# Start-up order: staging buffers for the weight split, first two image loads, and the waits of the engines before the first image

A Trainium2 kernel in raw Bass, reviewed for correctness before it was run.

## The reference

~~~python
import numpy as np
import jax
import jax.numpy as jnp
def _softmax(x, axis=-1):
    return jax.nn.softmax(x, axis=axis)
def _gelu(x):
    return jax.nn.gelu(x, approximate=True)
def _silu(x):
    return jax.nn.silu(x)
def _sigmoid(x):
    return jax.nn.sigmoid(x)
def _layernorm(x, axis=-1, eps=1e-5):
    m = jnp.mean(x, axis=axis, keepdims=True)
    v = jnp.var(x, axis=axis, keepdims=True)
    return (x - m) / jnp.sqrt(v + eps)
def _scatter_add(tgt, idx, src, axis=0):
    return tgt.at[idx].add(src)
def _segment_sum(src, seg, n):
    return jax.ops.segment_sum(src, seg, n)
kernel_name = 'mk_conv_preact_d2_conv_nchw512_33f758'
def setup_inputs(seed: int = 0):
    np.random.seed(seed)
    _w = jnp.asarray
    def _rec_inputs():
        import jax
        import jax.numpy as jnp
        _gk = jax.random.key(seed)
        x = -0.000125 + 0.9999 * jax.random.normal(jax.random.fold_in(_gk, 1), (16, 512, 64, 64), jnp.float32)
        return x
    x = _rec_inputs()
    def _L0_conv_setup():
        import jax, jax.numpy as jnp
        import numpy as np
        KERNEL_SIZE = 5
        EPS = 1e-06
        def spatial_descriptor(x, k):
            b, c, h, w = x.shape
            p = k // 2
            xp = jnp.pad(x, ((0, 0), (0, 0), (p, p), (p, p)))
            corrs = [jnp.sum(x * jax.lax.dynamic_slice(xp, (0, 0, di, dj), (b, c, h, w)), axis=1) for di in range(k) for dj in range(k)]
            return jnp.stack(corrs, axis=1)
        key = jax.random.key(seed)
        k1, k2 = jax.random.split(key)
        b, c, h, w = (16, 512, 64, 64)
        hidden = 512
        input_dim = c + KERNEL_SIZE * KERNEL_SIZE
        x = jax.random.normal(k1, (b, c, h, w), dtype=jnp.float32)
        W = jax.random.normal(k2, (hidden, input_dim), dtype=jnp.float32) * (1.0 / np.sqrt(input_dim))
        bias = jnp.zeros((hidden,), dtype=jnp.float32)
        return {'x': x, 'W': W, 'bias': bias}
    _L0_conv_all = _L0_conv_setup()
    _L0_conv_in = {k: v for k, v in _L0_conv_all.items() if k in ('W', 'bias', )}
    del _L0_conv_all
    def _L1_conv_setup():
        import jax, jax.numpy as jnp
        import numpy as np
        KERNELS = (1, 3, 5, 7, 9, 11, 13)
        def _maxpool_same(x, k):
            if k == 1:
                return x
            return jax.lax.reduce_window(x, -jnp.inf, jax.lax.max, window_dimensions=(1, 1, k, k), window_strides=(1, 1, 1, 1), padding='SAME')
        key = jax.random.key(seed)
        k_x, k_w1, k_b1, k_w2, k_b2 = jax.random.split(key, 5)
        b, c, h, w = (8, 512, 64, 64)
        c16 = c // 16
        x = jax.random.normal(k_x, (b, c, h, w), dtype=jnp.float32)
        w1 = jax.random.normal(k_w1, (c16, c), dtype=jnp.float32) * (1.0 / np.sqrt(c))
        b1 = jax.random.normal(k_b1, (c16,), dtype=jnp.float32) * 0.1
        w2 = jax.random.normal(k_w2, (c, c16), dtype=jnp.float32) * (1.0 / np.sqrt(c16))
        b2 = jax.random.uniform(k_b2, (c,), dtype=jnp.float32, minval=0.0, maxval=6.0)
        return {'x': x, 'w1': w1, 'b1': b1, 'w2': w2, 'b2': b2}
    _L1_conv_all = _L1_conv_setup()
    _L1_conv_in = {k: v for k, v in _L1_conv_all.items() if k in ('w1', 'b1', 'w2', 'b2', )}
    del _L1_conv_all
    return {
        "x": x,
        "L0_conv_W": _L0_conv_in["W"],
        "L0_conv_bias": _L0_conv_in["bias"],
        "L1_conv_w1": _L1_conv_in["w1"],
        "L1_conv_b1": _L1_conv_in["b1"],
        "L1_conv_w2": _L1_conv_in["w2"],
        "L1_conv_b2": _L1_conv_in["b2"],
    }
def reference(x, L0_conv_W, L0_conv_bias, L1_conv_w1, L1_conv_b1, L1_conv_w2, L1_conv_b2):
    import jax
    import jax.numpy as jnp
    def _L0_conv_ref(x, W, bias):
        import jax, jax.numpy as jnp
        import numpy as np
        KERNEL_SIZE = 5
        EPS = 1e-06
        def spatial_descriptor(x, k):
            b, c, h, w = x.shape
            p = k // 2
            xp = jnp.pad(x, ((0, 0), (0, 0), (p, p), (p, p)))
            corrs = [jnp.sum(x * jax.lax.dynamic_slice(xp, (0, 0, di, dj), (b, c, h, w)), axis=1) for di in range(k) for dj in range(k)]
            return jnp.stack(corrs, axis=1)
        k = KERNEL_SIZE
        gs = spatial_descriptor(x, k)
        norm = jnp.sqrt(jnp.sum(gs * gs, axis=1, keepdims=True) + EPS)
        gs = gs / norm
        feat = jnp.concatenate([x, gs], axis=1)
        out = jnp.einsum('bchw,oc->bohw', feat, W) + bias[None, :, None, None]
        return jax.nn.relu(out)
    def _L1_conv_ref(x, w1, b1, w2, b2):
        import jax, jax.numpy as jnp
        import numpy as np
        KERNELS = (1, 3, 5, 7, 9, 11, 13)
        def _maxpool_same(x, k):
            if k == 1:
                return x
            return jax.lax.reduce_window(x, -jnp.inf, jax.lax.max, window_dimensions=(1, 1, k, k), window_strides=(1, 1, 1, 1), padding='SAME')
        b, c, h, w = x.shape
        n_k = len(KERNELS)
        gap = jnp.mean(x, axis=(2, 3))
        hmid = jax.nn.relu(jnp.einsum('bc,ec->be', gap, w1) + b1)
        score = jnp.einsum('be,ce->bc', hmid, w2) + b2
        s = jax.nn.relu(score)
        q_s = jnp.clip(jnp.floor(jax.lax.stop_gradient(s)), 0, n_k - 2).astype(jnp.int32)
        q_b = q_s + 1
        pools = jnp.stack([_maxpool_same(x, k) for k in KERNELS], axis=2)
        s_out = jnp.take_along_axis(pools, q_s[:, :, None, None, None], axis=2)[:, :, 0]
        b_out = jnp.take_along_axis(pools, q_b[:, :, None, None, None], axis=2)[:, :, 0]
        frac_b = (s - q_s.astype(s.dtype))[:, :, None, None]
        frac_s = (q_b.astype(s.dtype) - s)[:, :, None, None]
        return frac_b * b_out + frac_s * s_out + x
    def _gn(v, G=32, eps=1e-5):
        B_, C_, H_, W_ = v.shape
        g = v.reshape(B_, G, C_ // G, H_, W_)
        m = jnp.mean(g, axis=(2, 3, 4), keepdims=True)
        s = jnp.var(g, axis=(2, 3, 4), keepdims=True)
        return ((g - m) / jnp.sqrt(s + eps)).reshape(v.shape)
    def _ln_c(v, eps=1e-6):
        m = jnp.mean(v, axis=1, keepdims=True)
        s = jnp.var(v, axis=1, keepdims=True)
        return (v - m) / jnp.sqrt(s + eps)
    def _ln_t(v, eps=1e-5):
        m = jnp.mean(v, axis=-1, keepdims=True)
        s = jnp.var(v, axis=-1, keepdims=True)
        return (v - m) / jnp.sqrt(s + eps)
    def _to_tokens(v):
        B_, C_, H_, W_ = v.shape
        return v.reshape(B_, C_, H_ * W_).transpose(0, 2, 1)
    def _from_tokens(t, like):
        B_, C_, H_, W_ = like.shape
        return t.transpose(0, 2, 1).reshape(B_, C_, H_, W_)
    x = x + _L0_conv_ref(_gn(x), L0_conv_W, L0_conv_bias)
    x = x + _L1_conv_ref(_gn(x), L1_conv_w1, L1_conv_b1, L1_conv_w2, L1_conv_b2)
    return x
_drawn_inputs = setup_inputs
def setup_inputs(seed=0):
    import zlib
    import numpy as np
    out = dict(_drawn_inputs(seed))
    spreads = {'L0_conv_bias': (0.0, 0.1)}
    factors = {'L1_conv_w1': 7.04, 'L1_conv_b1': 3.854}
    for name, (base, spread) in spreads.items():
        noise = np.random.default_rng([zlib.crc32(name.encode()), seed]).standard_normal(out[name].shape)
        drawn = base * np.exp(spread * noise) if base else spread * noise
        out[name] = jnp.asarray(drawn.astype(out[name].dtype))
    for name, factor in factors.items():
        out[name] = (out[name] * factor).astype(out[name].dtype)
    return out
~~~

## The kernel before

This version passed the check below.

Parts that the change does not touch are left out, as marked.

~~~python
import numpy as np
from contextlib import ExitStack
import concourse.bass as bass
from concourse import mybir
P = 128
C, H, W = 512, 64, 64
PIX = H * W
CT = C // P
ROWS = 8
CH = H // ROWS
CW = ROWS * W
NB = H // 2
PAIRS = ROWS // 2
PRING = 2 * PAIRS
AFTER, SAME, BEFORE = range(3)
KS = 5
D = KS * KS
CG = 16
HID = 32
NCLS = 6
SC = 64.0
EPS = 1e-5
EPS_D = 1e-6
RING = 4
LOWEST = -3.4028234663852886e38
PADY = 2
PADR = 6
REC = 4
MAGIC = 1.5 * 2.0 ** 23
BUFS = 4
TURN = 12
REP = 3 * 32
QUADS = 4
QW = CW // QUADS
def const_arrays():
    p = np.arange(P)
    band = (np.abs(p[:, None] % W - p[None, :] % W) <= KS // 2).astype(np.float32)
    pick = np.zeros((P, 3, 2, QUADS, 32), np.float32)
    for role in range(3):
# ... lines 40 to 50 left out
    ones = np.ones((P, P), np.float32)
    return np.concatenate([band, pick.reshape(P, -1), ssum, gavg, ident, before, ones], axis=1)
CONST_W = P + 3 * 2 * QUADS * 32 + P + 4 * P
def turned_rows():
# ... lines 55 to 61 left out
def build(nc, x, wt, wturn, bias, w1t, b1, w2t, b2, consts, out):
    fp32, fp16, i32 = mybir.dt.float32, mybir.dt.float16, mybir.dt.int32
    ALU, ACT, AX = mybir.AluOpType, mybir.ActivationFunctionType, mybir.AxisListType
    B = x.shape[0]
    NC = B * CT
    NPL = NC * P
    NT = -(-(NC + NCLS - 1) // BUFS) * BUFS
    COLS = min(8, NC // 2)
    assert NT % TURN == 0 and B >= 4 and (B - 2) % 7 == 0 and NC % (2 * COLS) == 0
    nc.disable_value_cache = True
    x_v = x.rearrange("b (t p) h w -> b p t (h w)", p=P)
    wturn_v = wturn.rearrange("a (b n) -> (a b) n", n=C)[0:64, :].rearrange("(m q) n -> m (q n)", q=2)
    out_rows = out.rearrange("b c h w -> (b c) (h w)")
    y_dram = nc.dram_tensor("y_planes", [NPL, PIX], fp32, kind="Internal").ap()
    y_v = y_dram.rearrange("(b t p) n -> b p t n", t=CT, p=P)
    wide_dram = nc.dram_tensor("wide_planes", [NPL, PIX], fp32, kind="Internal").ap()
    wide_v = wide_dram.rearrange("(b t p) n -> b p t n", t=CT, p=P)
    no_out = nc.dram_tensor("no_out", [NT, REC], fp32, kind="Internal").ap()
    rec_dram = nc.dram_tensor("plane_records", [NPL, REC], fp32, kind="Internal").ap()
    ctx = ExitStack()
    with ctx:
        def sem(name):
            return ctx.enter_context(nc.semaphore(name))
        def sb(name, shape, dt):
            return ctx.enter_context(nc.sbuf_tensor(name, shape, dt))
        cst = sb("cst", [P, CONST_W], fp32)
        o = 0
        band = cst[:, o:o + P]; o += P
        pick = cst[:, o:o + 6 * QUADS * 32].rearrange("p (r e t m) -> p r e t m", r=3, e=2, t=QUADS)
        o += 6 * QUADS * 32
# ... lines 92 to 101 left out
        aggx = sb("aggx", [P, CT, 2], fp32)
        aggy = sb("aggy", [P, CT, 2], fp32)
        ymv = sb("ymv", [P, B * CT * 2], fp32)
        gm = sb("gm", [P, CT], fp32)
        gd = sb("gd", [P, CT], fp32)
        grs = sb("grs", [P, CT], fp32)
        gbias = sb("gbias", [P, CT], fp32)
        grstd = sb("grstd", [P, CT], fp32)
        ARENA = 50944
        arena = sb("arena", [P, ARENA], fp32)
        pos = [0]
        def take(n):
            pos[0] += n
            assert pos[0] <= ARENA
            return arena[:, pos[0] - n:pos[0]]
        take(2 * CT * PIX)
        gh = take(CT * RING * CW // 2).bitcast(fp16).rearrange("p (t n) -> p t n", t=CT)
        gl = take(CT * RING * CW // 2).bitcast(fp16).rearrange("p (t n) -> p t n", t=CT)
        g32 = take(2 * CW).rearrange("p (s n) -> p s n", s=2)
        bq_off = pos[0]
        bq_at = [0, PAIRS * P, 2 * PAIRS * P]
        bq_all = take(2 * PAIRS * P + PRING * P)
        bq = [bq_all[:, 0:PAIRS * P], bq_all[:, PAIRS * P:2 * PAIRS * P], bq_all[:, 2 * PAIRS * P:]]
        sq = take(QW)
        fn = take(QW)
        fh = take(QW).bitcast(fp16).rearrange("p (s n) -> p s n", s=2)
        fl = take(QW).bitcast(fp16).rearrange("p (s n) -> p s n", s=2)
        tpair = take(CW).bitcast(fp16).rearrange("p (s n) -> p s n", s=2)
        pairs_f = take(CT * ROWS * (W // 2 + 1))
        pairs_m = pairs_f.rearrange("p (t h w) -> p t h w", t=CT, h=ROWS)
        relu = pairs_f[:, 0:2 * CW].rearrange("p (s n) -> p s n", s=2)
        wide_f = take(CT * CW)
        wide = wide_f.rearrange("p (t h w) -> p t h w", t=CT, h=ROWS)
        wh = take(CT * C // 2).bitcast(fp16).rearrange("p (t n) -> p t n", t=CT)
        wl = take(CT * C // 2).bitcast(fp16).rearrange("p (t n) -> p t n", t=CT)
        wd = take(2 * C // 2).bitcast(fp16)
        stage_w = arena[:, CT * PIX:CT * PIX + CT * C].rearrange("p (t n) -> p t n", t=CT)
        stage_d = arena[:, CT * PIX + CT * C:CT * PIX + (CT + 2) * C]
        def xs_quarter(par, q):
            return arena[:, bass.ds(par * (CT * PIX), CT * PIX)]\
                .rearrange("p (t n) -> p t n", t=CT)[:, :, q * (PIX // 4):(q + 1) * (PIX // 4)]
        v = lambda n: take(n)
        pos[0] = (B - 2) % 2 * CT * PIX
        w1_sb = v(CT * HID).rearrange("p (t e) -> p t e", t=CT)
        w2_sb = v(C)
        b1_sb = v(1)
        b2_sb = v(CT)
        pos[0] = 2 * CT * PIX
        sm, sd, sa, sr, scc, sgap = (v(NC) for _ in range(6))
        score, cls, fs, fb, tmp = (v(NC) for _ in range(5))
        hid = v(B)
        onehot = v(NCLS * NC)
        incl = v(NCLS * NC)
        rank = v(NCLS * NC)
        zeros = v(NC)
        tiles, tincl, tbase, tb128 = (v(NCLS) for _ in range(4))
        slot, slot_hi, slot_lo = (v(NC) for _ in range(3))
        plane_i = v(NC).bitcast(i32)
        plane_f = v(NC)
        lane_i = v(P).bitcast(i32)
        lane = v(P)
        at_lane = v(2 * COLS * P).rearrange("p (s j n) -> p s j n", s=2, j=COLS)
        at_tile = v(2 * COLS * NT).rearrange("p (s j n) -> p s j n", s=2, j=COLS)
        empty = v(NT)
        tnum_i = v(NT).bitcast(i32)
        tnum = v(NT)
        sel, unsel = (v(NT) for _ in range(2))
        not_first = v(1)
        tcls = v(NT)
        recs = v(NC * REC).rearrange("p (n e) -> p n e", e=REC)
        assert pos[0] <= 2 * CT * PIX + CT * RING * CW
        pos[0] = 0
        bufs = v(BUFS * PIX).rearrange("p (b n) -> p b n", b=BUFS)
        source = v(2 * (H + 2 * PADY) * W).rearrange("p (s h w) -> p s h w", s=2, w=W)
        hbuf_f = v((H + 2 * PADR) * W)
        hbuf = hbuf_f.rearrange("p (h w) -> p h w", w=W)
        small_f = v(2 * H * (W + 2))
        small = small_f.rearrange("p (s h w) -> p s h w", s=2, h=H)
        big = v(2 * PIX).rearrange("p (s n) -> p s n", s=2)
        half_m = v(36 * W)
        ids = v(NT)
        ids_i = v(NT).bitcast(i32)
        recs_in = v(BUFS * REC).rearrange("p (b e) -> p b e", e=REC)
        diag = v(2 * 2 * P).rearrange("p (s k n) -> p s k n", s=2, k=2)
        cls_i = v(NT).bitcast(i32)
        src_ids = v(NT).bitcast(i32)
        psum = ctx.enter_context(nc.psum_tensor("psum", [P, 8, 512], fp32))
        GRAM0, BANK_A, BANK_N = 4, 6, 7
        s_const = sem("s_const")
        s_wd_in = sem("s_wd_in")
        s_wsplit = sem("s_wsplit")
        x_loaded = [sem(f"x_loaded{q}") for q in range(4)]
        y_stored = [sem(f"y_stored{q}") for q in range(4)]
        s_xagg = sem("s_xagg")
        s_gavg = sem("s_gavg")
        s_gsq = sem("s_gsq")
        s_vchain = sem("s_vchain")
        s_carry_a = sem("s_carry_a")
        s_gh = sem("s_gh")
        s_gl = sem("s_gl")
        s_chunk_used = sem("s_chunk_used")
        s_gram = sem("s_gram")
        s_masked = sem("s_masked")
        s_turned = sem("s_turned")
        s_after = sem("s_after")
        s_pick = sem("s_pick")
        s_sq = sem("s_sq")
        s_norm = sem("s_norm")
        s_root = sem("s_root")
        s_rinv = sem("s_rinv")
        s_fn = sem("s_fn")
        s_th = sem("s_th")
        s_t = sem("s_t")
        grouped = [sem(f"grouped{h}") for h in range(2)]
        s_conv = sem("s_conv")
        s_relu = sem("s_relu")
        s_added = sem("s_added")
        s_y = sem("s_y")
        s_pairs = sem("s_pairs")
        s_middle = sem("s_middle")
        s_wide = sem("s_wide")
        s_order = sem("s_order")
        wide_stored = sem("wide_stored")
        s_ymv = sem("s_ymv")
        s_yagg = sem("s_yagg")
        s_newton = sem("s_newton")
# ... lines 228 to 237 left out
        s_rec = sem("s_rec")
        s_recs_clear = sem("s_recs_clear")
        s_onehot = sem("s_onehot")
        s_at = sem("s_at")
        s_placed = sem("s_placed")
        s_pads = sem("s_pads")
        gathered = [sem(f"gathered{b}") for b in range(BUFS)]
        sourced = [sem(f"sourced{b}") for b in range(2)]
        written = [sem(f"written{b}") for b in range(BUFS)]
        s_rows = sem("s_rows")
        s_own = sem("s_own")
        s_pool = sem("s_pool")
        s_diag = sem("s_diag")
        s_mix = sem("s_mix")
        s_first = sem("s_first")
        s_opened = sem("s_opened")
        s_res = sem("s_res")
        block = ctx.enter_context(nc.Block())
        GROUPED = 3 * QUADS * 16
        STATS_CHAIN = 7
        STATS_AT = 4
        def xs(ct, lo, n, par):
            return arena[:, bass.ds(par * (CT * PIX) + (ct * PIX + lo), n)]
        def classed(a):
            return a.rearrange("p (k s) -> p s k", k=8)
        def by_column(a):
            return a.rearrange("p (s k) -> p s k", k=8)
        def gram_parts(t):
            parts, row = [], 2 * t
            while row < min(2 * t + 4, H):
                end = min(2 * t + 4, H, (row // (RING * ROWS) + 1) * RING * ROWS)
                parts.append(((row - 2 * t) * W, (row % (RING * ROWS)) * W, (end - row) * W))
                row = end
            return parts
        @block.sync
        def _(sp):
            sp.dma_start(cst[:, :], consts[:, :]).then_inc(s_const, 16)
            sp.dma_start(bias_sb[:, :], bias.rearrange("(t p) -> p t", p=P),
                         allow_slow_non_contiguous=True).then_inc(s_const, 16)
            for q in range(4):
                sp.dma_start(xs_quarter(0, q), x_v[0, :, :, q * 1024:(q + 1) * 1024]).then_inc(x_loaded[q], 16)
                if q == 0:
                    sp.dma_start(stage_w, wt[0:C, :].rearrange("(t p) n -> p t n", p=P)).then_inc(s_const, 16)
                if q == 1:
                    for rep in range(3):
                        sp.dma_start(stage_d[32 * rep:32 * rep + 32, :], wturn_v).then_inc(s_wd_in, 16)
            sp.wait_ge(s_wsplit, 6)
            sp.wait_ge(s_vchain, 1)
            for q in range(4):
                sp.dma_start(xs_quarter(1, q), x_v[1, :, :, q * 1024:(q + 1) * 1024]).then_inc(x_loaded[q], 16)
            def regroup(i, c):
                n, half = i * CH + c, c % 2
                sp.wait_ge(s_th, n + 1)
                if not (isinstance(i, int) and i == 0 and c < 2):
                    sp.wait_ge(s_conv, (n - 1) * CT)
                for rep, src in ((0, fh), (1, fh), (2, fl)):
                    if rep == 2:
                        sp.wait_ge(s_t, n + 1)
                    for t in range(QUADS):
                        sp.dma_start(tpair[32 * rep:32 * rep + 32, half, t * QW:(t + 1) * QW],
                                     src[32 * t:32 * t + 32, half, :]).then_inc(grouped[half], 16)
            def store(i, q):
                sp.wait_ge(s_y, i * (CH * CT) + (q + 1) * 2 * CT)
                sp.dma_start(y_v[bass.ds(i, 1), :, :, q * 1024:(q + 1) * 1024].rearrange("b p t n -> p (b t) n"),
                             xs_quarter(i % 2, q)).then_inc(y_stored[q], 16)
            def store_wide(i, c):
                sp.wait_ge(s_wide, i * CH + c + 1)
                sp.dma_start(wide_v[bass.ds(i, 1), :, :, c * CW:(c + 1) * CW].rearrange("b p t n -> p (b t) n"),
                             wide_f.rearrange("p (t n) -> p t n", t=CT)).then_inc(wide_stored, 16)
            def load(i, q):
                sp.wait_ge(s_wide, i * CH + 2 * q + 2)
                sp.sem_inc(s_order, 1)
                sp.wait_ge(y_stored[q], (i + 1) * 16)
                sp.dma_start(xs_quarter(i % 2, q),
                             x_v[bass.ds(i + 2, 1), :, :, q * 1024:(q + 1) * 1024].rearrange("b p t n -> p (b t) n"))\
                  .then_inc(x_loaded[q], 16)
            def image(i, prev=True, load_prev=True, load_own=True):
                for c in range(CH):
                    if c >= 2:
                        store_wide(i, c - 2)
                    elif prev:
                        store_wide(i - 1, CH + c - 2)
                    regroup(i, c)
                    if c == 0 and prev:
                        store(i - 1, 3)
                    if c % 2 == 0 and c:
# ... lines 324 to 459 left out
        def _(act):
            def group_root(k):
                act.wait_ge(s_gavg, 2 * k + 2)
                act.activation(grs[:, :], psum[:, BANK_N, CT:2 * CT], ACT.Sqrt, bias=epsg[:, :]).then_inc(s_gsq, 1)
            def normalise(i, c, cts=range(CT), first=False):
                n0 = (i * CH + c) * CT
# ... lines 466 to 484 left out
                    pass
                else:
                    act.wait_ge(s_added, n - 1)
                act.activation(relu[:, o % 2, :], psum[:, o, :], ACT.Relu, bias=bias_sb[:, o:o + 1],
                               scale=1.0 / (SC * SC)).then_inc(s_relu, 1)
            def after(i, c):
                act.wait_ge(s_turned, i * CH + c + 1)
                n = (PAIRS - 1) * P if c == CH - 1 else PAIRS * P
                act.activation(bq[AFTER][:, 0:n], psum[:, BANK_N, 0:n], ACT.Copy).then_inc(s_after, 1)
            def image(i, last):
                for c in range(CH):
                    n = i * CH + c
                    first = isinstance(n, int) and n == 0
                    ahead = (i, c + 3) if c + 3 < CH else None if last else (i + 1, c + 3 - CH)
                    soon = ahead and c + 3 != CH
                    if soon:
                        normalise(*ahead, cts=(0, 1), first=first)
                    act.wait_ge(s_pick, n + 1)
                    act.activation(sq, psum[:, BANK_A, 0:QW], ACT.Square).then_inc(s_sq, 1)
                    if soon:
                        normalise(*ahead, cts=(2,))
                    act.wait_ge(s_norm, n + 1)
                    act.activation(sq, psum[:, BANK_N, 0:QW], ACT.Sqrt, bias=epsd[:, :]).then_inc(s_root, 1)
                    if not first:
                        for o in range(CT):
                            conv_out(n - 1, o)
                    if ahead and not soon:
                        normalise(*ahead, cts=(0, 1))
                    if c + 1 < CH:
                        after(i, c + 1)
                    elif not last:
                        after(i + 1, 0)
                    if ahead:
                        normalise(*ahead, cts=(3,) if soon else (2, 3))
                    if c == STATS_AT and not last:
                        group_root(i + 1)
            act.wait_ge(s_wsplit, 1)
            group_root(0)
            for c in range(3):
                normalise(0, c, first=True)
            after(0, 0)
            image(0, False)
            if B > 2:
                with act.Fori(1, B - 1) as i:
                    image(i, False)
            image(B - 1, True)
            for o in range(CT):
                conv_out(B * CH - 1, o)
            act.wait_ge(s_smm, 2)
            act.activation(sr, psum[:, 1, 0:NC], ACT.Sqrt, bias=epsg[:, :]).then_inc(s_sroot, 1)
            def diagonals(t, u):
                s = u % 2
                act.wait_ge(gathered[u], turns_done(t, u))
                if not (isinstance(t, int) and t < 2):
                    act.wait_ge(s_res, (t - 1) * 8)
                for k in range(2):
                    ins = act.activation(diag[:, s, k, :], ident, ACT.Copy, scale=recs_in[:, u, k + 1:k + 2])
                ins.then_inc(s_diag, 1)
            def first_terms(t, u):
                if not (isinstance(t, int) and t == 0):
                    act.wait_ge(s_res, t * 8)
                with act.If(class_of(t) < NCLS):
                    for b in range(8):
                        act.activation(psum[:, b, :], bufs[:, u, b * CW:(b + 1) * CW], ACT.Identity,
                                       bias=recs_in[:, u, 3:4], scale=recs_in[:, u, 0:1]).then_inc(s_first, 1)
                with act.Else():
                    act.sem_inc(s_first, 8)
                act.wait_ge(s_first, (t + 1) * 8)
                act.wait_ge(s_diag, t + 1)
                act.activation(recs_in[:, u, :], ident[:, 0:REC], ACT.Copy, scale=0.0)
            def results(t, u):
                act.wait_ge(s_diag, t + 1)
                with act.If(class_of(t) < NCLS):
                    for b in range(8):
                        act.wait_ge(s_mix, t * 8 + b + 1)
                        act.activation(bufs[:, u, b * CW:(b + 1) * CW], psum[:, b, :], ACT.Copy).then_inc(s_res, 1)
                with act.Else():
                    act.wait_ge(s_mix, t * 8 + 8)
                    if not (isinstance(t, int) and t == 0):
                        act.wait_ge(s_res, t * 8)
                    act.sem_inc(s_res, 8)
            def class_of(t):
                return act.value_load(cls_i[0:1, bass.ds(t, 1)], min_val=0, max_val=NCLS)
            def turns_done(t, u):
                return (t // BUFS + 1) * 32 if isinstance(t, int) else turns[0](t, u)
            turns = [None]
            def step(t, u):
                if not (isinstance(t, int) and t == 0):
                    results(t - 1, (u - 1) % BUFS)
                first_terms(t, u)
                if not (isinstance(t, int) and t + 1 >= NT):
                    diagonals(t + 1, (u + 1) % BUFS)
            act.wait_ge(s_sorted, 1)
            diagonals(0, 0)
            act.wait_ge(s_opened, 1)
            for u in range(TURN):
                step(u, u % BUFS)
            with act.Fori(1, NT // TURN - 1) as g:
                for u in range(TURN):
                    turns[0] = lambda t, b: (g * (TURN // BUFS) + ((u + 1) // BUFS + 1)) * 32
                    step(g * TURN + u, u % BUFS)
            for u in range(TURN):
                step(NT - TURN + u, u % BUFS)
            results(NT - 1, BUFS - 1)
        @block.vector
        def _(dve):
            def split_conv_weights():
                dve.wait_ge(s_const, 48)
                dve.tensor_scalar(stage_w, stage_w, SC, None, ALU.mult).then_inc(s_wsplit, 1)
                dve.wait_ge(s_wsplit, 1)
                dve.tensor_copy(wh, stage_w).then_inc(s_wsplit, 1)
                dve.wait_ge(s_wsplit, 2)
                dve.tensor_tensor(wl, stage_w, wh, ALU.subtract).then_inc(s_wsplit, 1)
            def split_descriptor_weights():
                dve.wait_ge(s_wd_in, 48)
                dve.tensor_scalar(stage_d[0:REP, :], stage_d[0:REP, :], SC, None, ALU.mult).then_inc(s_wsplit, 1)
                dve.wait_ge(s_wsplit, 4)
                dve.tensor_copy(wd[0:REP, :], stage_d[0:REP, :]).then_inc(s_wsplit, 1)
                dve.wait_ge(s_wsplit, 5)
                dve.tensor_tensor(wd[32:64, :], stage_d[32:64, :], wd[32:64, :], ALU.subtract).then_inc(s_wsplit, 1)
            def x_stats(i, c):
                dve.wait_ge(x_loaded[c // 2], (i + 1) * 16)
                for ct in range(CT):
                    last = dve.bn_stats(bnx[:, ct, c, :], xs(ct, c * CW, CW, i % 2))
                if c == CH - 1:
                    last.then_inc(s_vchain, 1)
            def group_sums(i):
                b = i * STATS_CHAIN
                dve.wait_ge(s_vchain, b + 1)
                dve.sem_inc(s_carry, 1)
                for ct in range(CT):
                    last = dve.bn_aggr(aggx[:, ct, :], bnx[:, ct, :, :].rearrange("p c s -> p (c s)"))
                last.then_inc(s_xagg, 1)
            def group_spreads(i):
                b = i * STATS_CHAIN
                dve.wait_ge(s_xagg, 2 * i + 1)
                dve.wait_ge(s_gavg, 2 * i + 1)
                dve.tensor_copy(gm[:, :], psum[:, BANK_N, 0:CT]).then_inc(s_vchain, 1)
                dve.wait_ge(s_vchain, b + 2)
                dve.tensor_tensor(gd[:, :], aggx[:, :, 0], gm[:, :], ALU.subtract).then_inc(s_vchain, 1)
                dve.wait_ge(s_vchain, b + 3)
                dve.tensor_tensor(gd[:, :], gd[:, :], gd[:, :], ALU.mult).then_inc(s_vchain, 1)
                dve.wait_ge(s_vchain, b + 4)
                dve.tensor_tensor(gd[:, :], gd[:, :], aggx[:, :, 1], ALU.add).then_inc(s_xagg, 1)
            def group_values(i):
                b = i * STATS_CHAIN
                dve.wait_ge(s_gsq, i + 1)
                dve.reciprocal(gd[:, :], grs[:, :]).then_inc(s_vchain, 1)
                dve.wait_ge(s_vchain, b + 5)
                dve.tensor_tensor(grs[:, :], gd[:, :], gd[:, :], ALU.mult).then_inc(s_vchain, 1)
                dve.wait_ge(s_vchain, b + 6)
                dve.scalar_tensor_tensor(grs[:, :], psum[:, BANK_N, CT:2 * CT], EPS, grs[:, :],
                                         ALU.add, ALU.mult).then_inc(s_vchain, 1)
                dve.wait_ge(s_vchain, b + 7)
                dve.tensor_scalar(grs[:, :], grs[:, :], -0.5 * SC, 1.5 * SC, ALU.mult, ALU.add).then_inc(s_newton, 1)
                dve.wait_ge(s_newton, 3 * i + 1)
                dve.tensor_tensor(grstd[:, :], grs[:, :], gd[:, :], ALU.mult).then_inc(s_newton, 1)
                dve.wait_ge(s_newton, 3 * i + 2)
                dve.scalar_tensor_tensor(gbias[:, :], gm[:, :], -1.0, grstd[:, :], ALU.mult, ALU.mult)\
                    .then_inc(s_newton, 1)
            def mask(i, t):
# ... lines 646 to 648 left out
                if t + 1 < NB:
                    dst = arena[:, bq_off + same:bq_off + 2 * before_ - same]\
                        .rearrange("p (r n) -> p r n", r=2)[:, :, 0:P]
                    dve.tensor_tensor(dst.rearrange("p r (k s) -> p r s k", k=8),
                                      psum[:, bank, 0:2 * P].rearrange("p (r s k) -> p r s k", r=2, k=8),
                                      band.rearrange("p (s k) -> p s k", k=8).unsqueeze(1).to_broadcast([P, 2, 16, 8]),
                                      ALU.mult).then_inc(s_masked, 1)
                    return
                dve.tensor_tensor(classed(bq_all[:, same:same + P]), by_column(psum[:, bank, 0:P]),
                                  by_column(band), ALU.mult).then_inc(s_masked, 1)
            def y_stats(i, c, o):
                n = (i * CH + c) * CT + o
# ... lines 661 to 663 left out
            def wide_rows(i, c):
                n = i * CH + c
                y = arena[:, bass.ds(i % 2 * (CT * PIX), CT * PIX)]\
                    .rearrange("p (t h w) -> p t h w", t=CT, w=W)[:, :, c * ROWS:(c + 1) * ROWS, :]
                half = W // 2
# ... lines 669 to 860 left out
            OWN = 20
# ... lines 862 to 927 left out
                    op(inner, sm_[:, :, 0:W], sm_[:, :, 2:W + 2])
                    op(bg, hbuf[:, PADR - 1:PADR - 1 + H, :], hbuf[:, PADR + 1:PADR + 1 + H, :], signal=s_pool)
                assert used[0] <= OWN
                dve.sem_inc(s_own, OWN - used[0])
            def tile(t, u, loaded=32, wide_loaded=None):
                cls_t = dve.value_load(cls_i[0:1, bass.ds(t, 1)], min_val=0, max_val=NCLS)
                def waits():
                    if not (isinstance(t, int) and t < 2):
                        dve.wait_ge(s_mix, (t - 1) * 8)
                    if not (isinstance(t, int) and t == 0):
                        dve.wait_ge(s_pool, t)
                def branch(lo, hi):
                    if lo == hi:
                        waits()
                        if lo == NCLS:
                            dve.sem_inc(s_own, OWN)
                            dve.sem_inc(s_rows, 1)
                            dve.sem_inc(s_pool, 1)
                        else:
                            if lo < 2:
                                dve.wait_ge(gathered[u], loaded)
                            else:
                                dve.wait_ge(sourced[u % 2], (t // 2 + 1) * 16 if wide_loaded is None else wide_loaded)
                            pools(t, u, lo)
                        return
                    mid = (lo + hi) // 2
                    with dve.If(cls_t < mid + 1):
                        branch(lo, mid)
                    with dve.Else():
                        branch(mid + 1, hi)
                branch(0, NCLS)
            dve.memset(epsd[:, :], EPS_D * SC * SC)
            dve.memset(epsg[:, :], EPS)
            for q in range(4):
                for e in range(2):
                    x_stats(0, 2 * q + e)
                if q == 0:
                    split_conv_weights()
                if q == 1:
                    split_descriptor_weights()
            group_sums(0)
            group_spreads(0)
            group_values(0)
            masks_of(0, 0, [[]] * PAIRS)
            image(0, first=True)
            with dve.Fori(1, B - 2) as i:
                image(i)
            image(B - 2, left=1)
            image(B - 1, left=0)
            for o in range(CT):
                y_stats(B - 1, CH - 1, o)
            wide_rows(B - 1, CH - 1)
            keep_stats(B - 1)
            sort_planes()
            for q in range(4):
                dve.wait_ge(y_stored[q], 16 * B)
            for side in (slice(0, PADY), slice(PADY + H, H + 2 * PADY)):
                dve.memset(source[:, :, side, :], LOWEST)
            for side in (slice(0, PADR), slice(PADR + H, H + 2 * PADR)):
                dve.memset(hbuf[:, side, :], LOWEST)
            dve.wait_ge(s_rec, 16)
            for s in range(2):
                dve.memset(small[:, s, :, 0:W + 2:W + 1], LOWEST).then_inc(s_pads, 1)
            dve.wait_ge(s_pads, 2)
            for u in range(TURN):
                tile(u, u % BUFS, (u // BUFS + 1) * 32)
            with dve.Fori(1, NT // TURN) as g:
                for u in range(TURN):
                    tile(g * TURN + u, u % BUFS, (g * (TURN // BUFS) + (u // BUFS + 1)) * 32,
                         (g * (TURN // 2) + (u // 2 + 1)) * 16)
        @block.tensor
        def _(pe):
            def product(dst, w, m, k, nk):
                return pe.matmul(dst, w, m, start=(k == 0), stop=(k == nk - 1))
            def gram(i, t):
                if not (isinstance(i, int) and i == 0 and t < 2):
                    pe.wait_ge(s_masked, i * NB + t - 1)
                own = ((2 * t) % (RING * ROWS)) * W
                for col, ring, n in gram_parts(t):
                    for ct in range(CT):
# ... lines 1008 to 1043 left out
            def turn_blocks(i, c):
                pe.wait_ge(s_masked, i * NB + PAIRS * (c + 1))
                if isinstance(i, int) and i == 0 and c == 0:
                    pe.wait_ge(s_vchain, STATS_CHAIN)
                else:
                    pe.wait_ge(s_root, i * CH + c)
# ... lines 1050 to 1053 left out
            def norm(i, c, last):
                pe.wait_ge(s_sq, i * CH + c + 1)
                if c == STATS_AT + 1 and not last:
                    pe.wait_ge(s_vchain, (i + 2) * STATS_CHAIN)
                pe.matmul(psum[:, BANK_N, 0:QW], ssum, sq, start=True, stop=True).then_inc(s_norm, 1)
            def tail(i, c):
# ... lines 1060 to 1065 left out
                        last = pe.matmul(dst[:, par], wd[0:REP, par * C + o * P:par * C + (o + 1) * P],
                                         src[:, par], start=False, stop=True, skip_group_check=True)
                    last.then_inc(s_conv, 1)
            def group_average(i):
                pe.wait_ge(s_xagg, 2 * i + 1)
                if not (isinstance(i, int) and i == 0):
                    pe.wait_ge(s_after, (i - 1) * CH + STATS_AT + 2)
                pe.matmul(psum[:, BANK_N, 0:CT], gavg, aggx[:, :, 0], start=True, stop=True).then_inc(s_gavg, 1)
            def group_spread(i):
                pe.wait_ge(s_xagg, 2 * i + 2)
                pe.matmul(psum[:, BANK_N, CT:2 * CT], gavg, gd[:, :], start=True, stop=True).then_inc(s_gavg, 1)
            def image(i, last):
                for c in range(CH):
                    nxt = (i, c + 1) if c + 1 < CH else None if last else (i + 1, 0)
                    convs = list(range(CT))
                    picks(i, c)
                    if nxt:
                        pe.wait_ge(s_gl, (i * CH + min(c + 3, CH)) * CT if c + 1 < CH else ((i + 1) * CH + 2) * CT)
                        gram(nxt[0], PAIRS * nxt[1])
                        gram(nxt[0], PAIRS * nxt[1] + 1)
                    if c:
                        tail(i, c - 1)
                    elif not (isinstance(i, int) and i == 0):
                        tail(i - 1, CH - 1)
                    norm(i, c, last)
                    if nxt:
                        gram(nxt[0], PAIRS * nxt[1] + 2)
                        gram(nxt[0], PAIRS * nxt[1] + 3)
                        conv(i, c, convs.pop(0))
                        turn_blocks(*nxt)
                    for n, o in enumerate(convs):
                        conv(i, c, o)
                        if c == STATS_AT and not last and n == 0:
                            group_average(i + 1)
                    if c == STATS_AT and not last:
                        group_spread(i + 1)
            pe.wait_ge(s_wsplit, 6)
            group_average(0)
            group_spread(0)
            for t in range(PAIRS):
                pe.wait_ge(s_gl, (2 if t == PAIRS - 1 else 1) * CT)
                gram(0, t)
            turn_blocks(0, 0)
            image(0, False)
            if B > 2:
                with pe.Fori(0, (B - 2) // 7) as g:
                    for e in range(7):
                        image(g * 7 + (e + 1), False)
            image(B - 1, True)
            tail(B - 1, CH - 1)
            stats = ymv[:, :].rearrange("p (n s) -> p n s", s=2)
            pe.wait_ge(s_relu, B * CH * CT)
            pe.wait_ge(s_sstat, 1)
            pe.matmul(psum[:, 0, 0:NC], gavg, sm, start=True, stop=True).then_inc(s_smm, 1)
            pe.wait_ge(s_sstat, 2)
            pe.matmul(psum[:, 1, 0:NC], gavg, tmp, start=True, stop=True).then_inc(s_smm, 1)
            pe.wait_ge(s_sstat, 3)
            pe.wait_ge(s_w12, 64)
            gap = sgap.rearrange("p (b t) -> p b t", t=CT)
            for ct in range(CT):
                last = product(psum[0:HID, 2, 0:B], w1_sb[:, ct, :], gap[:, :, ct], ct, CT)
            last.then_inc(s_smm, 1)
            pe.wait_ge(s_sstat, 4)
            for ct in range(CT):
                last = pe.matmul(psum[:, 3, ct * B:(ct + 1) * B], w2_sb[0:HID, ct * P:(ct + 1) * P], hid[0:HID, :],
                                 start=True, stop=True)
            last.then_inc(s_smm, 1)
            pe.wait_ge(s_sstat, 5)
            pe.matmul(psum[:, 4, 0:NCLS * NC], before, onehot, start=True, stop=True).then_inc(s_smm, 1)
            pe.matmul(psum[:, 5, 0:NCLS * NC], ones, onehot, start=True, stop=True).then_inc(s_smm, 1)
            def place(g, u):
                pe.wait_ge(s_at, g + 1)
                for j in range(COLS):
                    last = pe.matmul(psum[:, 6, 0:NT], at_lane[:, u, j, :], at_tile[:, u, j, :],
                                     start=isinstance(g, int) and g == 0 and j == 0, stop=True, skip_group_check=True)
                last.then_inc(s_placed, 1)
            place(0, 0)
            place(1, 1)
            if NC // COLS > 2:
                with pe.Fori(1, NC // (2 * COLS)) as h:
# ... lines 1146 to 1179 left out
def kernel(x, L0_conv_W, L0_conv_bias, L1_conv_w1, L1_conv_b1, L1_conv_w2, L1_conv_b2):
# ... lines 1181 to 1183 left out
    ins = {
        "x": x, "wt": L0_conv_W[:, :C].T, "wturn": L0_conv_W.T[turned_rows()].reshape(D, KS * C),
        "bias": L0_conv_bias, "w1t": L1_conv_w1.T, "b1": L1_conv_b1,
        "w2t": L1_conv_w2.T, "b2": L1_conv_b2, "consts": const_arrays(),
    }
    arrays, args = {}, []
    for name, a in ins.items():
        a = np.ascontiguousarray(a)
        arrays[f"in_{name}"] = a
        args.append(nc.dram_tensor(f"in_{name}", a.shape, mybir.dt.from_np(a.dtype), kind="ExternalInput").ap())
    out = nc.dram_tensor("out", x.shape, mybir.dt.float32, kind="ExternalOutput").ap()
# ... lines 1195 to 1198 left out
~~~

## The change

The change shortens the start of the kernel. The weight staging areas move out of the second image slot into `bq_all` and `wide_f`, which are idle at that time, so both first images can be queued at once and image 0 comes before the constants. The weight split moves behind the first group statistics on VectorE. ScalarE and TensorE wait only for the constants, and a small `Sqrt` loads the activation table early.

~~~diff
--- before.py
+++ after.py
@@ -134,10 +134,10 @@
         wide = wide_f.rearrange("p (t h w) -> p t h w", t=CT, h=ROWS)
         wh = take(CT * C // 2).bitcast(fp16).rearrange("p (t n) -> p t n", t=CT)
         wl = take(CT * C // 2).bitcast(fp16).rearrange("p (t n) -> p t n", t=CT)
         wd = take(2 * C // 2).bitcast(fp16)
-        stage_w = arena[:, CT * PIX:CT * PIX + CT * C].rearrange("p (t n) -> p t n", t=CT)
-        stage_d = arena[:, CT * PIX + CT * C:CT * PIX + (CT + 2) * C]
+        stage_w = bq_all.rearrange("p (t n) -> p t n", t=CT)
+        stage_d = wide_f[:, 0:2 * C]
         def xs_quarter(par, q):
             return arena[:, bass.ds(par * (CT * PIX), CT * PIX)]\
                 .rearrange("p (t n) -> p t n", t=CT)[:, :, q * (PIX // 4):(q + 1) * (PIX // 4)]
         v = lambda n: take(n)
@@ -187,8 +187,9 @@
         src_ids = v(NT).bitcast(i32)
         psum = ctx.enter_context(nc.psum_tensor("psum", [P, 8, 512], fp32))
         GRAM0, BANK_A, BANK_N = 4, 6, 7
         s_const = sem("s_const")
+        s_wt_in = sem("s_wt_in")
         s_wd_in = sem("s_wd_in")
         s_wsplit = sem("s_wsplit")
         x_loaded = [sem(f"x_loaded{q}") for q in range(4)]
         y_stored = [sem(f"y_stored{q}") for q in range(4)]
@@ -270,22 +271,19 @@
                 row = end
             return parts
         @block.sync
         def _(sp):
+            def load_first(i):
+                for q in range(4):
+                    sp.dma_start(xs_quarter(i, q), x_v[i, :, :, q * 1024:(q + 1) * 1024]).then_inc(x_loaded[q], 16)
+            load_first(0)
             sp.dma_start(cst[:, :], consts[:, :]).then_inc(s_const, 16)
             sp.dma_start(bias_sb[:, :], bias.rearrange("(t p) -> p t", p=P),
                          allow_slow_non_contiguous=True).then_inc(s_const, 16)
-            for q in range(4):
-                sp.dma_start(xs_quarter(0, q), x_v[0, :, :, q * 1024:(q + 1) * 1024]).then_inc(x_loaded[q], 16)
-                if q == 0:
-                    sp.dma_start(stage_w, wt[0:C, :].rearrange("(t p) n -> p t n", p=P)).then_inc(s_const, 16)
-                if q == 1:
-                    for rep in range(3):
-                        sp.dma_start(stage_d[32 * rep:32 * rep + 32, :], wturn_v).then_inc(s_wd_in, 16)
-            sp.wait_ge(s_wsplit, 6)
-            sp.wait_ge(s_vchain, 1)
-            for q in range(4):
-                sp.dma_start(xs_quarter(1, q), x_v[1, :, :, q * 1024:(q + 1) * 1024]).then_inc(x_loaded[q], 16)
+            sp.dma_start(stage_w, wt[0:C, :].rearrange("(t p) n -> p t n", p=P)).then_inc(s_wt_in, 16)
+            for rep in range(3):
+                sp.dma_start(stage_d[32 * rep:32 * rep + 32, :], wturn_v).then_inc(s_wd_in, 16)
+            load_first(1)
             def regroup(i, c):
                 n, half = i * CH + c, c % 2
                 sp.wait_ge(s_th, n + 1)
                 if not (isinstance(i, int) and i == 0 and c < 2):
@@ -517,9 +515,10 @@
                     if ahead:
                         normalise(*ahead, cts=(3,) if soon else (2, 3))
                     if c == STATS_AT and not last:
                         group_root(i + 1)
-            act.wait_ge(s_wsplit, 1)
+            act.wait_ge(s_const, 32)
+            act.activation(grs[:, :], band[:, 0:CT], ACT.Sqrt)
             group_root(0)
             for c in range(3):
                 normalise(0, c, first=True)
             after(0, 0)
@@ -588,9 +587,9 @@
             results(NT - 1, BUFS - 1)
         @block.vector
         def _(dve):
             def split_conv_weights():
-                dve.wait_ge(s_const, 48)
+                dve.wait_ge(s_wt_in, 16)
                 dve.tensor_scalar(stage_w, stage_w, SC, None, ALU.mult).then_inc(s_wsplit, 1)
                 dve.wait_ge(s_wsplit, 1)
                 dve.tensor_copy(wh, stage_w).then_inc(s_wsplit, 1)
                 dve.wait_ge(s_wsplit, 2)
@@ -960,15 +959,13 @@
             dve.memset(epsg[:, :], EPS)
             for q in range(4):
                 for e in range(2):
                     x_stats(0, 2 * q + e)
-                if q == 0:
-                    split_conv_weights()
-                if q == 1:
-                    split_descriptor_weights()
             group_sums(0)
             group_spreads(0)
             group_values(0)
+            split_conv_weights()
+            split_descriptor_weights()
             masks_of(0, 0, [[]] * PAIRS)
             image(0, first=True)
             with dve.Fori(1, B - 2) as i:
                 image(i)
@@ -1098,15 +1095,16 @@
                         if c == STATS_AT and not last and n == 0:
                             group_average(i + 1)
                     if c == STATS_AT and not last:
                         group_spread(i + 1)
-            pe.wait_ge(s_wsplit, 6)
+            pe.wait_ge(s_const, 32)
             group_average(0)
             group_spread(0)
             for t in range(PAIRS):
                 pe.wait_ge(s_gl, (2 if t == PAIRS - 1 else 1) * CT)
                 gram(0, t)
             turn_blocks(0, 0)
+            pe.wait_ge(s_wsplit, 6)
             image(0, False)
             if B > 2:
                 with pe.Fori(0, (B - 2) // 7) as g:
                     for e in range(7):
~~~

## The check

The check is the build for the chip, then a run in the instruction-level simulator with its race detector on. The run must end, and the outputs must be finite and agree with the reference within bounds. The ways it can end:

A. it passes
B. a data race: two accesses to the same memory (SBUF, PSUM or DRAM) that nothing orders, a PSUM bank conflict among them
C. a semaphore race: a wait that different increments can meet, or an increment or clear that is not ordered with a wait and can change what the wait sees
D. deadlock or hang: instructions wait on each other for ever, whether the build finds the cycle, the simulator stops, or the run times out
E. NaN or inf turns up in an output or on the way
F. wrong values: finite, but they differ from the reference by more than the check allows
G. a read of memory that was never written or still holds another tile's data, or an access out of bounds
H. the build refuses the kernel: no space, an operand or instruction that the hardware rules do not allow, or a check of the builder such as low-precision accumulation
I. the chip stops the program with an error

## The review, before the run

**Staging in `bq_all`.** The size is 2·4·128 + 8·128 = 2048 floats, and `stage_w` needs 4·512 = 2048, so it fits.
- The last reader is the `wl` subtract (`s_wsplit` 3). VectorE then passes `dve.wait_ge(s_wsplit, 4)` and 5 before `masks_of(0, 0, …)` writes `bq_all`.
- ScalarE writes `bq[AFTER]` only after `s_turned`. TensorE raises that after `s_masked` reaches 4, which comes after the split. Safe.

**Staging in `wide_f`.** `stage_d` takes 1024 of 2048 columns, and its 96 rows are filled by three DMAs counted as 48.
- Its last reader is the sixth split step. The first `wide_rows` consumes results of `image(0)`, which TensorE enters only after `pe.wait_ge(s_wsplit, 6)`. Safe.

**Weights `wh`, `wl`, `wd`.** They are read in `conv` and `tail`, behind that same wait. The shown grams use `gh` and `gl`, not the weights, and `group_average` and `group_spread` use constants. Safe.

**Constants.** `s_const` now receives exactly two DMAs, so 32 is its full count. ScalarE and TensorE wait for 32.
- VectorE no longer waits on `s_const` but reads `band` in `mask`. By then it has passed `s_gavg`, which TensorE raised after its own `s_const` wait. Ordered.
- `epsg` reaches `group_root(0)` through `s_xagg` and `s_gavg`. Ordered.
- A hidden wait for `s_const` 48 would hang, but none is shown.

**Cycles.** VectorE finishes its statistics without needing the split. The split needs only DMAs that wait on nothing, and `image(0)` needs the split. No cycle.

**Dummy `Sqrt`.** It writes `grs` without an increment, and `group_root(0)` writes `grs` later on the same engine. No semaphore lies between the two writes.
- The engine is in order, so the final value is likely right.
- The old code does wait for its own reads before overwriting, for example `act.wait_ge(s_res, t * 8)` ahead of `first_terms`. A strict detector may therefore object. This is the second doubt.

**`x_loaded[q]`.** This deserves the least trust. `load_first(0)` and `load_first(1)` both increment the same four semaphores, and SP has no wait between them.
- For each q, image 0's DMA adds 16 and image 1's DMA adds another 16.
- VectorE waits in `x_stats(0, c)` with `dve.wait_ge(x_loaded[c // 2], (i + 1) * 16)`, which is 16. Both DMAs may be in flight then, so any mixture of their increments can make up that 16.
- The Trainium skill, in "DMA: Bandwidth & Descriptors", says that a DMA's engines finish independently, that completion is not FIFO per issuing engine, and that two DMAs in flight need separate semaphores. Sharing the SP queue therefore does not close this.

The old code had two waits before image 1.
- `sp.wait_ge(s_wsplit, 6)` protected the staging memory.
- `sp.wait_ge(s_vchain, 1)` had no memory to protect, since image 0's statistics read slot 0 and image 1 lands in slot 1. Its effect was that all eight `x_stats(0, ·)` waits had passed before any `x_loaded[q]` could move towards 32.

Moving the staging justifies dropping the first wait but not the second. Elsewhere the kernel has one semaphore per buffer slot in `grouped[half]`, `gathered[u]` and `sourced[u % 2]`. The new `s_wt_in` keeps `s_const` clean for the same reason.

**Numerics.** The arithmetic of split, statistics and normalisation is unchanged. The dummy takes the root of 0 or 1, which is finite.

**Capacity.** One more semaphore fits, and no new arena space is taken.

If the detector judges the ordering of increments against waits, it should stop at the first `x_loaded` wait, whatever order the DMAs happen to land in.

Chances: A 14%, B 15%, C 63%, D 3%, E 1%, F 1%, G 1%, H 1%, I 1%.

Forecast: C

## The result

The version failed with a semaphore race.

~~~text
SemaphoreRace: DVE (I-12492) waits for semaphore $104 x_loaded0 >= 16, which can be met by SP (I-52) (incremented it to 16) and also by SP (I-62) (incremented it to 32): on hardware the wait may pass after either.
~~~

## The repair

A later version passed the same check. Against the failing version:

~~~diff
--- before.py
+++ after.py
@@ -99,18 +99,19 @@
         epsg = sb("epsg", [P, 1], fp32)
         bnx = sb("bnx", [P, CT, CH, 6], fp32)
         bny = sb("bny", [P, CT, CH, 6], fp32)
         aggx = sb("aggx", [P, CT, 2], fp32)
         aggy = sb("aggy", [P, CT, 2], fp32)
         ymv = sb("ymv", [P, B * CT * 2], fp32)
         gm = sb("gm", [P, CT], fp32)
         gd = sb("gd", [P, CT], fp32)
         grs = sb("grs", [P, CT], fp32)
+        warm = sb("warm", [P, 1], fp32)
         gbias = sb("gbias", [P, CT], fp32)
         grstd = sb("grstd", [P, CT], fp32)
         ARENA = 50944
         arena = sb("arena", [P, ARENA], fp32)
         pos = [0]
         def take(n):
             pos[0] += n
             assert pos[0] <= ARENA
             return arena[:, pos[0] - n:pos[0]]
@@ -276,18 +277,19 @@
                 for q in range(4):
                     sp.dma_start(xs_quarter(i, q), x_v[i, :, :, q * 1024:(q + 1) * 1024]).then_inc(x_loaded[q], 16)
             load_first(0)
             sp.dma_start(cst[:, :], consts[:, :]).then_inc(s_const, 16)
             sp.dma_start(bias_sb[:, :], bias.rearrange("(t p) -> p t", p=P),
                          allow_slow_non_contiguous=True).then_inc(s_const, 16)
             sp.dma_start(stage_w, wt[0:C, :].rearrange("(t p) n -> p t n", p=P)).then_inc(s_wt_in, 16)
             for rep in range(3):
                 sp.dma_start(stage_d[32 * rep:32 * rep + 32, :], wturn_v).then_inc(s_wd_in, 16)
+            sp.wait_ge(s_vchain, 1)
             load_first(1)
             def regroup(i, c):
                 n, half = i * CH + c, c % 2
                 sp.wait_ge(s_th, n + 1)
                 if not (isinstance(i, int) and i == 0 and c < 2):
                     sp.wait_ge(s_conv, (n - 1) * CT)
                 for rep, src in ((0, fh), (1, fh), (2, fl)):
                     if rep == 2:
                         sp.wait_ge(s_t, n + 1)
@@ -511,19 +513,19 @@
                     if c + 1 < CH:
                         after(i, c + 1)
                     elif not last:
                         after(i + 1, 0)
                     if ahead:
                         normalise(*ahead, cts=(3,) if soon else (2, 3))
                     if c == STATS_AT and not last:
                         group_root(i + 1)
             act.wait_ge(s_const, 32)
-            act.activation(grs[:, :], band[:, 0:CT], ACT.Sqrt)
+            act.activation(warm[:, :], band[:, 0:1], ACT.Sqrt)
             group_root(0)
             for c in range(3):
                 normalise(0, c, first=True)
             after(0, 0)
             image(0, False)
             if B > 2:
                 with act.Fori(1, B - 1) as i:
                     image(i, False)
             image(B - 1, True)
~~~

## Which parts matter

Each of these was run through the same check:

- only the part of the repair at lines 108 to 108 (from `gbias = sb("gbias", [P, CT], fp32)`) of the failing version: failed with a semaphore race, as before
- only the part of the repair at lines 285 to 285 (from `load_first(1)`) of the failing version: failed with a data race ("RaceCondition: Single-core race (core 0) / WRITE(grs) without proper synchronization with prior op WRITE(grs) which is Activation instruction #1, but this WRITE is only synchronized with Activation instructions through #0. / Prior Instruction I-6153 : ACT Activation wait:S[s_const]>=32 out=[dt.float32@grs_set:[[4, 128], [1, 4]]] in=[dt.float32@cst_set:[[1536, 128], [1, 4]], 0, 1, 0] func=ActivationFunctionType.Sqrt ")
- the repair without its part at lines 285 to 285 (from `load_first(1)`) of the failing version: failed with a semaphore race, as before
- the repair without its part at lines 520 to 520 (from `act.activation(grs[:, :], band[:, 0:CT], ACT.Sqrt)`) of the failing version: failed with a data race ("RaceCondition: Single-core race (core 0) / WRITE(grs) without proper synchronization with prior op WRITE(grs) which is Activation instruction #1, but this WRITE is only synchronized with Activation instructions through #0. / Prior Instruction I-6153 : ACT Activation wait:S[s_const]>=32 out=[dt.float32@grs_set:[[4, 128], [1, 4]]] in=[dt.float32@cst_set:[[1536, 128], [1, 4]], 0, 1, 0] func=ActivationFunctionType.Sqrt ")

## Why

**The fault.** In the failing version both first loads add to the same four semaphores, through the line `.then_inc(x_loaded[q], 16)` inside `load_first(i)`. Between `load_first(0)` and `load_first(1)` SP executes only `dma_start` calls and no wait. Image 1 can therefore be in flight while VectorE still waits for image 0.

**How the message comes about.** VectorE runs `dve.wait_ge(x_loaded[c // 2], (i + 1) * 16)`, which for i = 0 is a wait for 16. The first quarter of image 0 takes `x_loaded0` from 0 to 16. The first quarter of image 1 takes it from 16 to 32. Nothing orders the second step after the wait, so either can satisfy it.

The instruction numbers fit this:
- I-52 is quarter 0 of image 0, followed by its three other quarters.
- Then come the constants, the bias, `stage_w` and three `stage_d` DMAs.
- That makes ten DMAs from I-52 on, so the next one, I-62, is quarter 0 of image 1.

**What the old code had.** It had two waits before image 1. `sp.wait_ge(s_wsplit, 6)` guarded the staging memory, which then lay in slot 1. `sp.wait_ge(s_vchain, 1)` guarded no memory, because image 0 uses slot 0 and image 1 uses slot 1. `s_vchain` first rises on the last `bn_stats` of `x_stats(0, 7)`, after VectorE has passed all its `x_loaded` waits for image 0. The change removed both; moving the staging made only the first superfluous.

**A second fault behind it.** `act.activation(grs[:, :], band[:, 0:CT], ACT.Sqrt)` writes `grs` and raises no semaphore. `group_root(0)` then writes `grs` after waiting only on `s_gavg`. TensorE raises that through waits on `s_const` and `s_xagg`, none of which depends on the dummy instruction.

This matches "only synchronized with Activation instructions through #0". The printed message breaks off before it names the later write. `group_root(0)` follows from the code: VectorE's own write of `grs` comes after `s_gsq`, which is raised later on ScalarE.

**Which repair lines matter.**
- Line 285, `sp.wait_ge(s_vchain, 1)` before `load_first(1)`, removes the semaphore race. Without it the version fails as before. With it alone the semaphore race is gone and the race on `grs` appears. It is a real cure: image 1's loads cannot start until VectorE has passed every `x_loaded` wait for image 0.
- Line 520, which sends the dummy result to `warm`, removes the data race. The repair without it fails there. It also removes the cause, since the unused result no longer shares memory with `grs`.
- Line 108 only allocates `warm`. Alone it changes nothing.

Both 285 and 520 are needed; 520 in turn needs the name that 108 defines. The moved staging areas, `s_wt_in`, the later weight split and the new waits for `s_const` remain in the passing version and have no part in either failure.

**Not settled.** Separate semaphores for the two first images should also remove the first race; not run. No run shows wrong numbers from either fault.

## On a chip

The semaphore race can do harm: the Trainium skill, "DMA: Bandwidth & Descriptors", says that engines finish independently and reports stale partitions on trn2 when two DMAs in flight shared a semaphore, so `bn_stats` could read part of image 0 before it lands. Here an engine would have to run ten DMAs ahead of another, and how likely that is was not run. For the two writes of `grs` on the same engine nothing shown establishes harm on a chip.

## The review in hindsight

The forecast was right in letter and cause. The deciding step was to put the wait value next to both increments: 16 from image 0, another 16 from image 1, and no SP wait between them. The review then asked what each removed wait had protected, and saw that `sp.wait_ge(s_vchain, 1)` guarded the count rather than any memory.

It also found the second fault: "No semaphore lies between the two writes." It left this as "A strict detector may therefore object", although the code could settle more. The wait in `group_root(0)` is on `s_gavg`, and tracing that back through TensorE and VectorE reaches no ScalarE instruction. The runs show that the check does refuse it once the first race is gone.

One phrase is too broad: "any mixture of their increments can make up that 16". By the DMA page the review cites, an engine's semaphore write lands after all earlier writes of that engine. If both quarters are spread over all 16 engines, as the page gives for 128 partitions, an engine's increment for image 1 follows its own for image 0. The early pass needs one engine far ahead of another. The conclusion is unaffected.

## What to carry to other kernels

When a change removes a wait because its buffer has moved, check what else the wait held apart, in particular two DMAs that increment one semaphore while a consumer waits for the lower value. For such a wait, it is enough to use one semaphore per transfer in flight, or to issue the second after every consumer has passed its wait. Give a warm-up instruction an output of its own: here a second ScalarE write to the same buffer, behind no wait that depends on the first write, was refused by the race detector. A first error can hide a second, so follow every doubt to its end.
